# A change to a kernel

A Trainium2 kernel in raw Bass. Each change is traced through the code before it is run; then its result is given, and at the end why.

## The inputs

From the reference program:

~~~python
kernel_name = 'mk_gnn_resnorm_d2_gnn_r32_08b7fe'
_drawn_inputs = setup_inputs
def setup_inputs(seed: int=0):
    np.random.seed(seed)
    _w = jnp.asarray
    def _rec_inputs():
        import jax
        import jax.numpy as jnp
        _gk = jax.random.key(seed)
        x = -0.0002117 + 1 * jax.random.normal(jax.random.fold_in(_gk, 1), (3125, 256), jnp.float32)
        src = jax.random.randint(jax.random.fold_in(_gk, 2), (50000,), 0, 3125, jnp.int32)
        dst = jnp.minimum((3125 * jax.random.uniform(jax.random.fold_in(_gk, 3), (50000,)) ** 2.0).astype(jnp.int32), 99999)
        _o = jnp.argsort(dst, stable=True)
        src = src[_o]
        dst = dst[_o]
        edge_weight = jax.random.uniform(jax.random.fold_in(_gk, 12), (50000,), jnp.float32, 0.0, 1)
        return (x, src, dst, edge_weight)
    x, src, dst, edge_weight = _rec_inputs()
    def _L0_gnn_setup():
        import jax, jax.numpy as jnp
        import numpy as np
        N_NODES = 3125
        N_EDGES = 50000
        IN_FEATS = 256
        OUT_FEATS = 256
        key = jax.random.key(seed)
        k_h, k_norm, k_w, k_b, k_src, k_dst = jax.random.split(key, 6)
        stdv = 1.0 / np.sqrt(OUT_FEATS)
        return {'h': jax.random.normal(k_h, (N_NODES, IN_FEATS), dtype=jnp.float32), 'sym_norm': jax.random.uniform(k_norm, (N_EDGES,), dtype=jnp.float32), 'W': jax.random.uniform(k_w, (IN_FEATS, OUT_FEATS), dtype=jnp.float32, minval=-stdv, maxval=stdv), 'b': jax.random.uniform(k_b, (OUT_FEATS,), dtype=jnp.float32, minval=-stdv, maxval=stdv), 'src': jax.random.randint(k_src, (N_EDGES,), 0, N_NODES, dtype=jnp.int32), 'dst': jax.random.randint(k_dst, (N_EDGES,), 0, N_NODES, dtype=jnp.int32)}
    _L0_gnn_all = _L0_gnn_setup()
    _L0_gnn_in = {k: v for k, v in _L0_gnn_all.items() if k in ('W', 'b')}
    del _L0_gnn_all
    def _L1_gnn_setup():
        import jax, jax.numpy as jnp
        import numpy as np
        N_NODES = 50000
        N_EDGES = 25000
        HIDDEN = 256
        K_HOP = 3
        key = jax.random.key(seed)
        k1, k2, k3, k4 = jax.random.split(key, 4)
        x = jax.random.normal(k1, (N_NODES, HIDDEN), dtype=jnp.float32)
        W = jax.random.normal(k2, (K_HOP, HIDDEN, HIDDEN), dtype=jnp.float32) / jnp.sqrt(HIDDEN).astype(jnp.float32)
        b = jnp.zeros((K_HOP, HIDDEN), dtype=jnp.float32)
        src = jax.random.randint(k3, (N_EDGES,), 0, N_NODES, dtype=jnp.int32)
        dst = jax.random.randint(k4, (N_EDGES,), 0, N_NODES, dtype=jnp.int32)
        return {'x': x, 'W': W, 'b': b, 'src': src, 'dst': dst}
    _L1_gnn_all = _L1_gnn_setup()
    _L1_gnn_in = {k: v for k, v in _L1_gnn_all.items() if k in ('W', 'b')}
    del _L1_gnn_all
    return {'x': x, 'src': src, 'dst': dst, 'edge_weight': edge_weight, 'L0_gnn_W': _L0_gnn_in['W'], 'L0_gnn_b': _L0_gnn_in['b'], 'L1_gnn_W': _L1_gnn_in['W'], 'L1_gnn_b': _L1_gnn_in['b']}
def setup_inputs(seed=0):
    import zlib
    import numpy as np
    out = dict(_drawn_inputs(seed))
    spreads = {'L1_gnn_b': (0.0, 0.1)}
    factors = {'L0_gnn_b': 2.893}
    for name, (base, spread) in spreads.items():
        noise = np.random.default_rng([zlib.crc32(name.encode()), seed]).standard_normal(out[name].shape)
        drawn = base * np.exp(spread * noise) if base else spread * noise
        out[name] = jnp.asarray(drawn.astype(out[name].dtype))
    for name, factor in factors.items():
        out[name] = (out[name] * factor).astype(out[name].dtype)
    return out
~~~

## The kernel

This version passes the check below. Parts that the changes do not touch are left out, as marked.

~~~python
import concourse.bass as bass
from concourse import mybir
from contextlib import ExitStack
F32 = mybir.dt.float32
F16 = mybir.dt.float16
BF16 = mybir.dt.bfloat16
I32 = mybir.dt.int32
ALU = mybir.AluOpType
ACT = mybir.ActivationFunctionType
AX = mybir.AxisListType
P = 128
N, D, E = 3125, 256, 50000
HOPS = 3
NT = -(-N // P)
NLAST = N - (NT - 1) * P
NPAD = NT * P
HALVES = D // P
PARTS = 3
BC = 2
UB = 4
UC = UB * BC
NU = -(-E // (P * UC))
CH = NU * UC
SETS = 2
NPAIRS = NU // 2
assert NU == 2 * NPAIRS + 1
NB = NU * UB
W = 64
WB = 32
WA = 16
ND = 1536
GC = 512
GD = ND // GC
AW = ND + WA
ACCW = NPAD + W
MN = NT * WA
LEAD = 9
DENSE_UNITS = 11
HOP_UNITS = 15
ROW_BLOCKS = 6
FIRST = NU - HOP_UNITS
EVACS = (4, 8, DENSE_UNITS)
CHOOSE = 3
REST = 24
TAILS = {8: (0, 2), 9: (2, 5), 10: (5, 8), 11: (8, 12), 12: (12, 17), 13: (17, 21), 14: (21, REST)}
EARLY_TILES = 8
LATE_UNITS = 12
LOOP_UNITS = NU - LATE_UNITS
LOOP_PAIRS = LOOP_UNITS // 2
assert LOOP_UNITS == 2 * LOOP_PAIRS + 1
LATE_TAILS = {1: (0, 2), 2: (2, 4), 3: (4, 6), 4: (6, 8), 5: (8, 10), 6: (10, 12), 7: (12, 15), 8: (15, 18),
              9: (18, 20), 10: (20, 21), 11: (21, 22)}
LATE_REST = 24
LAG = 3
CHUNKS = -(-E // P)
assert CHUNKS > CH - BC
COUNTED = 3
REST_1 = 22
DEGREES = {6: (0, 8), 10: (8, 16), 11: (16, 19), 12: (19, 21), 13: (21, 22)}
SCALED = [*DEGREES.values(), (REST_1, NT)]
PADU = 2
HEAD = 21
PAD_DST = 8000
EXACT = 256.0
BEHIND = 1
HALF = UB // 2
LINE = 32
def settled(i, b):
    tiles = max([hi for u, (lo, hi) in [*TAILS.items(), *DEGREES.items()] if u <= i], default=0)
    return tiles - 1 if i == HOP_UNITS - 1 and b < HALF else tiles
def needed(u, b):
    late = [hi for i, (lo, hi) in LATE_TAILS.items() if LOOP_UNITS + i <= u + 1]
    return max([settled(u - FIRST, b), *late, (LATE_REST if b >= HALF else LATE_REST - 1) if u == NU - 1 else 0])
def late_tails(i, b):
    lo, hi = LATE_TAILS.get(i, (0, 0))
    return [lo + k for k in range(hi - lo) if k * (2 if hi - lo == 2 else 1) == b]
def tails_in(f, i):
    lo, hi = TAILS.get(i, (0, 0))
    return lo, min(hi, REST_1) if f == 1 else hi
def tails_at(f, i, blocks):
    lo, hi = tails_in(f, i)
    return [lo + k for k in range(hi - lo) if min(k + int(i == DENSE_UNITS), UB - 1) in blocks]
def slots_of(b, u=0):
    return [k for k in range(b * BC, (b + 1) * BC) if u * UC + k < CHUNKS]
NEED_STEPS = [n for n in range(NB) if n == 0 or needed(*divmod(n, UB)) > needed(*divmod(n - 1, UB))]
SPREAD = 16
EPS = 1e-5
def gnn_program(nc, x, src_c, dst_c, wt_c, dst_r, w0, b0, w1, b1, out):
    ctx = ExitStack()
    with ctx:
        def sb(name, shape, dt):
            return ctx.enter_context(nc.sbuf_tensor(name, shape, dt))
        def ps(name, shape):
            return ctx.enter_context(nc.psum_tensor(name, shape, F32))
        def sem(name):
            return ctx.enter_context(nc.semaphore(name))
        cmin_d = nc.dram_tensor("cmin_d", (1, CH), F32).ap()
        stat_d = nc.dram_tensor("stat_d", (3, NB), F32).ap()
        x1_d = nc.dram_tensor("x1_d", (NPAD, D), F32).ap()
        hp_d = [nc.dram_tensor(f"hp_d{i}", (NPAD, PARTS * D), BF16).ap() for i in range(2)]
# ... lines 101 to 109 left out
        KEY, SRCR, LOC, WT, SRCT = range(5)
        srow = sb("srow", [NB // BC, 2 * BC * BC + 3 * BC], F32)
        stat = sb("stat", [P, 3, NB], F32)
        LEAST, BUILT, RANGE = range(3)
# ... lines 114 to 134 left out
        A = sb("A", [P, NT, AW], BF16)
        hp = sb("hp", [P, NT, PARTS, D], BF16)
# ... lines 137 to 142 left out
        IN_ROWS = ROW_BLOCKS * BC * PARTS * D // 2 // D
# ... lines 144 to 148 left out
        def in_hp(shape, dt):
            at[0] = -(-at[0] // LINE) * LINE
            size = 1
            for n in shape[1:]:
                size *= n
            size *= 2 if dt in (F32, I32) else 1
            view = hp_flat[0:shape[0], at[0]:at[0] + size]
            at[0] += size
            return view if dt is BF16 else view.bitcast(dt)
        RD = BC * BC * P
# ... lines 159 to 183 left out
        def row_slot(p, k):
            n = p * UC + k
            return rows_f[:, n * D:n * D + D]
        def row_of(n, k):
            return n % ROW_BLOCKS * BC + k % BC
        norm = sb("norm", [P, 2, NT], F32)
        ring = sb("ring", [P, ACCW], F32)
        indeg = ring[0:1, :]
        viol = sb("viol", [P, 1], F32)
        xp = ring[:, 0:4 * D].rearrange("p (k d) -> p k d", k=4)
        vv = ring[:, 4 * D:8 * D].rearrange("p (k d) -> p k d", k=4)
        xin = ring[:, 8 * D:12 * D].rearrange("p (k d) -> p k d", k=4)
        res = ring[:, 4 * D:12 * D].rearrange("p (k d) -> p k d", k=8)
        xp_mid = edge_mem[:, 0:4 * D].rearrange("p (k d) -> p k d", k=4)
        vv_mid = edge_mem[:, 4 * D:8 * D].rearrange("p (k d) -> p k d", k=4)
        def xp_of(f):
            return xp_mid if 0 < f < HOPS else xp
        def vv_of(f):
            return vv_mid if 0 < f < HOPS else vv
        bst = sb("bst", [P, 4, 6], F32)
        mv = sb("mv", [P, 4, 2], F32)
# ... lines 205 to 211 left out
        def share_bank(f, i):
            return psG if i == 0 else psH
        def share(f, b):
            at = (b % 2) * HALVES * W
            bank = share_bank(f, b // 2) if f or b < 2 else psW[b - 2]
            return bank[:, at:at + HALVES * W].rearrange("p (h d) -> p h d", h=HALVES)
        def share_deg(f, b):
            at = 2 * HALVES * W + (b % 2) * W
            return share_bank(f, b // 2)[0:1, at:at + W]
        s_in = sem("s_in")
        s_inr = sem("s_inr")
        s_src = sem("s_src")
        s_wts = sem("s_wts")
        s_need = sem("s_need")
        s_iota = sem("s_iota")
        s_const = sem("s_const")
        s_hist = sem("s_hist")
        s_srow = sem("s_srow")
        s_sd = sem("s_sd")
        s_cmin = sem("s_cmin")
        s_cbase = sem("s_cbase")
        s_st = sem("s_st")
        s_scal = sem("s_scal")
        s_dve = sem("s_dve")
        s_tick = sem("s_tick")
        s_viol = sem("s_viol")
        s_vsum = sem("s_vsum")
        s_deg = sem("s_deg")
        s_norm = sem("s_norm")
        s_bld = sem("s_bld")
        s_clear = sem("s_clear")
        s_eq = sem("s_eq")
        s_unit = sem("s_unit")
        s_evac = sem("s_evac")
        s_adda = sem("s_adda")
        s_csum = sem("s_csum")
        s_ind = sem("s_ind")
        s_bias = sem("s_bias")
        s_late = sem("s_late")
        s_path = sem("s_path")
        s_turn = sem("s_turn")
        HOP_LANDED = [sem(f"hop_landed{g}") for g in range(ROW_BLOCKS)]
        def landed_by(f, n):
            own = [16 * len(slots_of(m % UB, FIRST + m // UB)) for m in range(n % ROW_BLOCKS, HOP_UNITS * UB, ROW_BLOCKS)]
            return (f - 1) * sum(own) + sum(own[:n // ROW_BLOCKS + 1])
        def phase_sems(f):
            first, last, name = f == 0, f == HOPS, f"f{f}"
            def only(use, what):
                return sem(f"{name}_{what}") if use else None
            return {
                "landed": [[sem(f"{name}_landed{p}_{b}") for b in range(UB)] for p in range(SETS)] if first
                else HOP_LANDED,
                "staged": sem(f"{name}_staged"),
                "hot": sem(f"{name}_hot"),
                "done": sem(f"{name}_done"),
                "added": sem(f"{name}_added"),
                "round": sem(f"{name}_round"),
                "lin": sem(f"{name}_lin"),
                "nrm": sem(f"{name}_nrm"),
                "clear": only(not first, "clear"),
                "degs": only(f == 1, "degs"),
                "dense": only(not first, "dense"),
                "aggr": only(not first, "aggr"),
                "xin": [sem(f"{name}_xin{k}") for k in range(8 if last else 4)] if first or last else None,
                "out": [sem(f"{name}_out{k}") for k in range(4)] if first or last else None,
                "free": only(first or last, "free"),
                "var": only(first or last, "var"),
                "std": only(first or last, "std"),
                "vhi": only(not last, "vhi"),
                "rem": only(not last, "rem"),
                "mid": only(not last, "mid"),
                "low": only(not last, "low"),
                "hpd": only(not last, "hpd"),
            }
        S = [phase_sems(f) for f in range(HOPS + 1)]
        EARLY = {
# ... lines 288 to 294 left out
        LATE = {
# ... lines 296 to 300 left out
        def tile_rows(t):
            return NLAST if t == NT - 1 else P
        def even_parts(t):
            even = tile_rows(t) // SPREAD * SPREAD
            return [r for r in ((0, even), (even, tile_rows(t))) if r[0] < r[1]]
        def rounds_of(eng):
            return eng.value_load(scal[0:1, 0:1], min_val=1, max_val=NPAD // WA + 1)
        def build_pairs_of(eng):
            return eng.value_load(scal[0:1, 1:2], min_val=1, max_val=NPAIRS)
        def loop_pairs_of(eng):
            return eng.value_load(scal[0:1, 2:3], min_val=LOOP_PAIRS, max_val=NPAIRS)
        def loop_units_of(eng):
            return eng.value_load(scal[0:1, 3:4], min_val=LOOP_UNITS - 1, max_val=NU * (NPAD // WA + 1))
        def extra_rounds_of(eng):
            return eng.value_load(scal[0:1, 4:5], min_val=0, max_val=NPAD // WA + 1)
# ... lines 316 to 320 left out
            def pair(m, j, build):
                for p in (1, 0):
                    u = 2 * m + 2 - p
                    use = j * NPAIRS + m if p else j * (NPAIRS + 1) + m + 1
                    unit(u, p, use, j * NU + u, j * nbu + u if build else None, j * (2 * NPAIRS) + u)
# ... lines 326 to 342 left out
        def loop_end(eng):
            return eng.snap(loop_units_of(eng) * UB)
        def free_at(first, q, b):
            return q * UB + UB + b + 1 if first else q * UB + b + 1
        def build_banks(b):
            return [psA[b % 2][:, c * GC:c * GC + MN] for c in range(BC)]
        def col_sum(g):
            return (psA[1][0:1, 0:GC], psA[1][0:1, GC:2 * GC], psH[0:1, 0:GC])[g]
        def lin_bank(f, t):
            if f == 0 and t >= LATE_REST:
                return psW[t % 2][:, 0:D]
            return psA[int(f > 0 and t >= EARLY_TILES)][:, (t % 2) * GC:(t % 2) * GC + D]
        def turned(lo, hi):
            return psA[0][:, GC + lo:GC + hi]
        def psD(g, h):
            return psA[g][:, h * GC:(h + 1) * GC] if g < 2 else psW[h][:, :]
        OPEN0, REST0, CLOSE0 = 7, 8, 6
        PER0 = OPEN0 + REST0 + CLOSE0
        CLEARS = 3
        ADDA = 1 + (UB - 1) * BC
        block = ctx.enter_context(nc.Block())
        @block.sync
        def _(sp):
# ... lines 366 to 381 left out
            for f in range(HOPS + 1):
# ... lines 383 to 387 left out
                def load(t):
                    k, n = t % depth, P if last else tile_rows(t)
                    if t >= depth:
                        sp.wait_ge(s["free"], t - depth + 1)
                    if t == NT - 1 and f == 0:
                        sp.wait_ge(s_const, 2)
                    sp.dma_start(slots[0:n, k, :], source[t * P:t * P + n, :]).then_inc(s["xin"][k], 16)
# ... lines 395 to 397 left out
                for step in range(NT + 3):
                    t = step
                    if (f == 0 or last) and t < NT:
                        if t + depth - 1 < NT:
                            load(t + depth - 1)
                        if f == 0:
                            sp.wait_ge(s["nrm"], t + 1)
                            sp.dma_start(x1_d[t * P:(t + 1) * P, :], xp[:, t % 4, :]).then_inc(s["out"][t % 4], 16)
                        else:
                            sp.wait_ge(s["nrm"], t + 1)
                            for lo, hi in even_parts(t):
                                sp.dma_start(out[t * P + lo:t * P + hi, :],
                                             xp[lo:hi, t % 4, :]).then_inc(s["out"][t % 4], 16)
                    t = step - 3
                    if not last and t >= 0:
                        sp.wait_ge(s["low"], t + 1)
                        sp.dma_start(hp_d[f % 2][t * P:(t + 1) * P, :],
                                     hp[:, t, :, :].rearrange("p k d -> p (k d)")).then_inc(s["hpd"], 16)
                if f == 0 or last:
                    for k in range(4):
# ... lines 418 to 438 left out
            def gather_unit(p, q, j):
                for b in range(UB):
                    pool.wait_ge(S[0]["staged"], (q + SETS * j) * UB + b + 1)
                    pool.sem_inc(s_tick, 1)
                    for c in range(BC):
                        k = b * BC + c
                        at = p * UC + k
                        pool.indirect_dma_start(row_slot(p, k), None, x,
                                                bass.IndirectOffsetOnAxis(ap=stage[:, at:at + 1], axis=0)
                                                ).then_inc(S[0]["landed"][p][b], 16)
# ... lines 449 to 483 left out
                def hop_gather(r, n, k, column):
                    pool.indirect_dma_start(rows[:, row_of(n, k), :], None, hp_d[(f - 1) % 2],
                                            bass.IndirectOffsetOnAxis(ap=column, axis=0)
                                            ).then_inc(r["landed"][n % ROW_BLOCKS], 16)
# ... lines 488 to 509 left out
        def _(act):
            act.wait_ge(s_src, 16)
            nc.scalar.copy(stage[:, :], src[:, 0:SETS * UC]).then_inc(S[0]["staged"], SETS * UB)
            act.wait_ge(s_const, 1)
            nc.scalar.copy(acc[:, :, :].rearrange("p h n -> p (h n)"),
                           zcol[:, 0:1].to_broadcast([P, HALVES * ACCW])).then_inc(S[0]["added"], 1)
            def evacuate(b, n):
                act.wait_ge(s_adda, n * BC + 1)
                for c, bank in enumerate(build_banks(b)):
                    act.wait_ge(s_bld, n * BC + c + 1 + UC)
                    nc.scalar.copy(share_a[:, b * BC + c, :], bank).then_inc(s_evac, 1)
            def stage_block(u, p, b):
                at = p * UC + b * BC
                nc.scalar.copy(stage[:, at:at + BC],
                               src[:, bass.ds(u * UC + b * BC, BC)]).then_inc(S[0]["staged"], 1)
            def first_unit(u, p, use, q, qb, late):
                first = isinstance(u, int)
                for b in range(UB):
                    if b >= BEHIND:
                        stage_next(u, p, q, b - BEHIND)
                    elif not first:
                        stage_next(u - 1, (p - 1) % SETS, q - 1, b + UB - BEHIND)
                    if qb is not None:
                        evacuate(b, qb * UB + b)
                    if b == 0 and not first:
                        columns_of_next(u, p, q)
            def columns_of_next(u, p, q):
                if not isinstance(u, int):
                    act.wait_ge(S[0]["hot"], q * UB)
                nc.scalar.copy(unit_tabs[(p + 1) % SETS][:, :, :].rearrange("p i c -> p (i c)"),
                               edge_mem[:, bass.ds(u * 5 * UC + 5 * UC, 5 * UC)]).then_inc(s_unit, 1)
            def stage_next(u, p, q, b):
                act.wait_ge(S[0]["done"], q * UB + (SETS * UB + b + 1))
                stage_block(u + SETS, p, b)
            def stage_rest(j, loop_groups):
                last = loop_groups * SETS
                for b in range(UB - BEHIND, UB):
                    stage_next(last, 0, j * NU + last, b)
            def clear():
                for bank in (psG, *psW):
                    nc.scalar.copy(bank[:, :], zcol[:, 0:1].to_broadcast([P, GC])).then_inc(s_clear, 1)
            def open_round(j):
                with act.If(j > 0):
                    act.wait_ge(S[0]["round"], j * PER0 + CLOSE0 + 1)
                    act.sem_inc(s_tick, 1)
                    clear()
                    act.wait_ge(S[0]["done"], (j * NU + SETS) * UB)
                    act.wait_ge(S[0]["staged"], j * ((NU + SETS) * UB))
                    act.sem_inc(s_tick, 1)
                    for p in range(SETS):
                        for b in range(UB):
                            stage_block(p, p, b)
                act.wait_ge(s_clear, j * CLEARS + CLEARS)
            def columns_of_first(j):
                act.wait_ge(S[0]["round"], j * PER0 + PER0)
                columns_of_next(0, 0, j * NU)
            clear()
            nc.scalar.copy(A[:, :, :].rearrange("p q d -> p (q d)").bitcast(F32),
                           zcol[:, 0:1].to_broadcast([P, NT * AW // 2])).then_inc(s_adda, 1)
            act.sem_inc(s_adda, ADDA - 1)
            act.sem_inc(s_evac, 2 * BC)
            first_block_loops(act, first_unit, ahead=open_round, after_first=columns_of_first, after_loops=stage_rest)
            act.wait_ge(s_deg, 1)
            nc.scalar.activation(norm[:, 0, :], norm[:, 0, :], ACT.Sqrt).then_inc(s_norm, 1)
            act.wait_ge(s_norm, 1)
            def tail(f, steps):
                s = S[f]
                last = f == HOPS
                xp, vv = xp_of(f), vv_of(f)
                for t in steps:
                    if (f == 0 or last) and t < NT:
                        act.wait_ge(s["var"], t + 1)
                        nc.scalar.activation(sd[:, t % 4:t % 4 + 1], mv[:, t % 4, 1:2], ACT.Sqrt,
                                             bias=epsc[:, 0:1]).then_inc(s["std"], 1)
                    a = t - 1
                    if not last and 0 <= a < NT:
                        act.wait_ge(s["nrm"], a + 1)
                        if a >= 4:
                            act.wait_ge(s["low"], a - 3)
                        scale = norm[:, 0, a:a + 1]
                        nc.scalar.activation(vv[:, a % 4, :], xp[:, a % 4, :], ACT.Relu if f else ACT.Copy,
                                             scale=scale)
                        nc.scalar.activation(hp[:, a, 0, :], xp[:, a % 4, :], ACT.Relu if f else ACT.Copy,
                                             scale=scale).then_inc(s["vhi"], 1)
                    m = t - 2
                    if not last and 0 <= m < NT:
                        act.wait_ge(s["rem"], m + 1)
                        nc.scalar.copy(hp[:, m, 1, :], vv[:, m % 4, :]).then_inc(s["mid"], 1)
                        if f == 0:
                            nc.scalar.copy(acc[:, :, m * P:(m + 1) * P],
                                           zcol[:, 0:1].unsqueeze(2).to_broadcast([P, HALVES, P])
                                           ).then_inc(S[1]["clear"], 1)
            tail(0, range(NT + 2))
            act.wait_ge(s_path, 1)
            extra = extra_rounds_of(act)
            for f in range(1, HOPS + 1):
                s = S[f]
                def stage_early(i, b):
                    nc.scalar.copy(stage[:, b * BC:(b + 1) * BC],
                                   src[:, bass.ds(i * UC + b * BC, BC)]).then_inc(EARLY["staged"], 1)
                with act.If(extra > 0):
                    with act.Fori(0, extra) as j:
                        for b in range(UB):
                            stage_early(0, b)
                        with act.Fori(0, NU) as i:
                            q = extra * ((f - 1) * NU) + j * NU + i
                            for b in range(UB):
                                act.wait_ge(EARLY["landed"][b], (q * 16 + 16) * BC)
                                act.sem_inc(s_tick, 1)
                                stage_early(i + 1, b)
                        act.wait_ge(EARLY["staged"], (extra * ((NU + 1) * (f - 1)) + (j + 1) * (NU + 1)) * UB)
                        act.sem_inc(s_tick, 1)
                for t in range(NT + 2):
                    for g, (lo, hi) in enumerate(SCALED):
                        if f == 1 and lo == t:
                            act.wait_ge(s_deg, g + 2)
                            nc.scalar.activation(norm[:, 1, lo:hi], norm[:, 1, lo:hi], ACT.Sqrt).then_inc(s_norm, 1)
                    tail(f, [t])
        @block.vector
        def _(dve):
            chain = [0]
            def start(ins):
                chain[0] += 1
                ins.then_inc(s_dve, 1)
                return chain[0]
            def link(ins):
                dve.wait_ge(s_dve, start(ins))
            ops = {"ts": nc.vector.tensor_scalar, "tt": nc.vector.tensor_tensor,
                   "stt": nc.vector.scalar_tensor_tensor, "cp": nc.vector.tensor_copy,
                   "red": nc.vector.tensor_reduce, "set": nc.vector.memset,
                   "rec": nc.vector.reciprocal}
            def v(name, *args, **kw):
                link(ops[name](*args, **kw))
            def by_unit(tab):
                return tab[:, :].rearrange("p (u c) -> p u c", c=UC)
            def column(i):
                return edge_tab[:, :, i, :]
            def per_chunk(tab):
                return tab[:, :].unsqueeze(2).to_broadcast([P, NB, BC])
            def per_block(tab):
                return tab[:, :].rearrange("p (b c) -> p b c", c=BC)
# ... lines 651 to 672 left out
            def blocks(tab):
                return tab.rearrange("p (b c) -> p b c", c=BC)
            v("red", chunk_min, rows_v, axis=AX.X, op=ALU.min)
            even = itmp[0:NB // BC, 0:four]
            v("cp", even, chunk_min)
            v("ts", even, even, -2, None, ALU.bitwise_and)
            nc.vector.tensor_copy(chunk_min, even).then_inc(s_srow, 1)
            v("stt", drow[:, :], drow[:, :], float(NPAD), drow[:, :], ALU.is_lt, ALU.mult)
            v("red", chunk_max, rows_v, axis=AX.X, op=ALU.max)
            dve.wait_ge(s_srow, 1)
            v("red", block_min, blocks(chunk_min), axis=AX.X, op=ALU.min)
            v("red", block_range, blocks(chunk_max), axis=AX.X, op=ALU.max)
            v("tt", block_range, block_range, block_min, ALU.subtract)
            v("tt", chunk_max, chunk_max, chunk_min, ALU.subtract)
            v("red", built, blocks(chunk_max), axis=AX.X, op=ALU.max)
            v("ts", built, built, float(W // WA), None, ALU.mult)
            nc.vector.scalar_tensor_tensor(built, block_range, float(W // WB), built, ALU.mult,
                                           ALU.max).then_inc(s_srow, 1)
            dve.wait_ge(s_src, 16)
            dve.wait_ge(s_in, 32)
            v("cp", dst[:, :], dst_i[:, :])
            v("ts", itmp[:, :], src[:, 0:CH], P - 1, None, ALU.bitwise_and)
            v("cp", column(SRCR), by_unit(itmp))
            v("cp", column(WT), by_unit(wt))
# ... lines 697 to 721 left out
            def open_block(j):
                with dve.If(j > 0):
                    first_close(j * NU)
                    run_chain(S[0]["round"], j * PER0, close_first)
                run_chain(S[0]["round"], j * PER0 + CLOSE0, open_first)
                dve.wait_ge(s_clear, j * CLEARS + CLEARS)
                dve.sem_inc(s_tick, 1)
            def plan_late(j):
                run_chain(S[0]["round"], j * PER0 + CLOSE0 + OPEN0, open_rest)
                dve.wait_ge(s_need, len(NEED_STEPS))
                with dve.If(j < 1):
                    for step in plan:
                        link(step())
                    dve.sem_inc(s_scal, 1)
            def run_chain(chained, done, steps):
                for i, make in enumerate(steps):
                    make().then_inc(chained, 1)
                    dve.wait_ge(chained, done + i + 1)
                dve.sem_inc(s_tick, 1)
# ... lines 741 to 743 left out
                def units(tab):
                    return tab[:, cs].rearrange("p (u c) -> p u c", c=UC)
                def by_block(tab):
                    return tab[:, cs].rearrange("p (u b c) -> p u b c", b=UB, c=BC)
# ... lines 748 to 796 left out
            def starts(tab, at, n, most):
                _, regs = nc.values_load_multi_w_load_instructions(
                    tab[0:1, bass.ds(at, n)], engines=[mybir.EngineType.DVE], min_val=0, max_val=most,
                    skip_runtime_bounds_check_because="the starts are clamped to it")
                return regs
            def add_gather(b, gst, q, width):
                dve.wait_ge(S[0]["done"], q * UB + (SETS - 1) * UB + (1 if b < 2 else b) + 1)
                dve.wait_ge(S[0]["added"], q * UB + b + 1)
                win = acc[:, :, bass.ds(gst[b], width)]
                vec.tensor_tensor(win, win, share(0, b)[:, :, 0:width], ALU.add).then_inc(S[0]["added"], 1)
            def add_build(b, c, ast, n):
                dve.wait_ge(s_evac, n * BC + c + 1 + 2 * BC)
                dve.wait_ge(s_adda, n * BC + c + ADDA)
                win = A[:, :, bass.ds(ast[b * BC + c], WA)]
                vec.tensor_tensor(win, win, share_a[:, b * BC + c, :].rearrange("p (q d) -> p q d", d=WA),
                                  ALU.add).then_inc(s_adda, 1)
            def count_late(u, p):
                def spread(tab, n):
                    at = tab[:, bass.ds(u * COUNTED - COUNTED, COUNTED)]
                    return at.unsqueeze(2).to_broadcast([P, COUNTED, n])
                vec.tensor_tensor(hot_l[p][:, :, :], iotr[:, :].unsqueeze(1).to_broadcast([P, COUNTED, P]),
                                  spread(late_r, P), ALU.is_equal)
                vec.tensor_tensor(hot_lq[p][:, :, 0:NT], iotr[:, 0:NT].unsqueeze(1).to_broadcast([P, COUNTED, NT]),
                                  spread(late_q, NT), ALU.is_equal).then_inc(s_late, 1)
            def first_unit(u, p, use, q, qb, late):
# ... lines 822 to 828 left out
                def gather_add(b):
                    if adds:
                        add_gather(b, gst, q, width)
                def build_add(b, c):
                    if builds:
                        add_build(b, c, ast, (qb - 1) * UB + b)
                for b in range(UB):
# ... lines 836 to 840 left out
                    def spread(i, n):
                        return unit_tab[:, i, c0:c0 + BC].unsqueeze(2).to_broadcast([P, BC, n])
# ... lines 843 to 866 left out
                    elif b == 1:
                        build_add(0, 0)
                        gather_add(2)
                        build_add(0, 1)
                        if late is not None:
                            count_late(u, p)
                    elif b == 2:
# ... lines 874 to 877 left out
            def close_build(qb, nbu):
                ast = starts(atab, nbu * UC, UC, ND)
                for b in range(UB):
                    for c in range(BC):
                        add_build(b, c, ast, (qb - 1) * UB + b)
            def first_close(q):
                gst = starts(gtab, NU * UB, UB, NPAD)
                for b in range(UB):
                    add_gather(b, gst, q, W)
# ... lines 887 to 890 left out
            def source_norms():
                dve.wait_ge(s_hist, 1)
                v("ts", norm[:, 0, :], hist, 1.0, None, ALU.max)
                vec.reciprocal(norm[:, 0, :], norm[:, 0, :]).then_inc(s_deg, 1)
                v("red", viol[:, :], hist, axis=AX.X, op=ALU.max)
                vec.tensor_scalar(viol[:, :], viol[:, :], EXACT, None, ALU.is_gt).then_inc(s_viol, 1)
            def first_sparse():
                before = slice(0, FIRST * UB)
                v("tt", bt1[:, before], stat[:, LEAST, before], stat[:, RANGE, before], ALU.add)
                v("red", scf[:, 2:3], bt1[:, before], axis=AX.X, op=ALU.max)
                v("ts", scf[:, 2:3], scf[:, 2:3], float(ND), None, ALU.is_lt)
            def choose_path():
                dve.wait_ge(s_vsum, 1)
                v("ts", thr[:, 1:2], psH[:, P:P + 1], 0.0, None, ALU.is_equal)
                v("ts", thr[:, 0:1], thr[:, 1:2], float(ND), None, ALU.mult)
                v("tt", scf[:, 2:3], scf[:, 2:3], thr[:, 1:2], ALU.mult)
                v("stt", scf[:, 2:3], scf[:, 0:1], 1.0, scf[:, 2:3], ALU.is_equal, ALU.mult)
                v("tt", scf[:, 2:3], scf[:, 2:3], scf[:, 3:4], ALU.mult)
                v("ts", scf[:, 2:3], scf[:, 2:3], -1.0, 1.0, ALU.mult, ALU.add)
                v("tt", scf[:, 2:3], scf[:, 2:3], scf[:, 0:1], ALU.mult)
                vec.tensor_copy(scal[:, 4:5], scf[:, 2:3]).then_inc(s_path, 1)
            def tail(f, steps):
                s = S[f]
                last = f == HOPS
                normed = f == 0 or last
                xp, vv = xp_of(f), vv_of(f)
                for step in steps:
                    t = step
                    if t < NT:
                        k = t % 4
                        dve.wait_ge(s["lin"], t + 1)
                        if t >= 4 and not last:
                            dve.wait_ge(s["vhi"], t - 3)
                        if t >= 4 and normed:
                            dve.wait_ge(s["out"][k], 16 * (t // 4))
                        if f == 0:
                            biased = start(vec.tensor_tensor(xp[:, k, :], lin_bank(0, t), b0s[:, :], ALU.add))
                            dve.wait_ge(s["xin"][k], 16 * (t // 4 + 1))
                            dve.wait_ge(s_dve, biased)
                            vec.scalar_tensor_tensor(xp[:, k, :], xp[:, k, :], 0.0, xin[:, k, :],
                                                     ALU.max, ALU.add).then_inc(s["free"], 1)
                        elif last:
                            for n in range(3) if t == 0 else [t + 2] if t + 2 < NT else []:
                                dve.wait_ge(s["xin"][n % 8], 16 * (n // 8 + 1))
                                vec.tensor_tensor(res[:, n % 8, :], res[:, n % 8, :], b1s[:, HOPS - 1, :],
                                                  ALU.add).then_inc(s_bias, 1)
                            dve.wait_ge(s_bias, t + 1)
                            vec.scalar_tensor_tensor(xp[:, k, :], lin_bank(f, t), norm[:, 1, t:t + 1],
                                                     res[:, t % 8, :], ALU.mult, ALU.add).then_inc(s["free"], 1)
                        else:
                            vec.scalar_tensor_tensor(xp[:, k, :], lin_bank(f, t), norm[:, 1, t:t + 1],
                                                     b1s[:, f - 1, :], ALU.mult, ALU.add).then_inc(s["nrm"], 1)
                    k, kb = t % 4, (t - 1) % 4
                    before = normed and 1 <= t < NT + 1
                    if before:
                        dve.wait_ge(s["std"], t)
                        inverse = start(vec.reciprocal(rs[:, kb:kb + 1], sd[:, kb:kb + 1]))
                    if normed and t < NT:
                        dve.wait_ge(s["free"], t + 1)
                        stats = start(vec.bn_stats(bst[:, k, :], xp[:, k, :]))
                    if before:
                        dve.wait_ge(s_dve, inverse)
                        vec.tensor_scalar(xp[:, kb, :], xp[:, kb, :], mv[:, kb, 0:1], rs[:, kb:kb + 1],
                                          ALU.subtract, ALU.mult).then_inc(s["nrm"], 1)
                    if normed and t < NT:
                        dve.wait_ge(s_dve, stats)
                        vec.bn_aggr(mv[:, k, :], bst[:, k, :]).then_inc(s["var"], 1)
                    t = step - 2
                    if not last and 0 <= t < NT:
                        k = t % 4
                        dve.wait_ge(s["vhi"], t + 1)
                        vec.tensor_tensor(vv[:, k, :], vv[:, k, :], hp[:, t, 0, :],
                                          ALU.subtract).then_inc(s["rem"], 1)
                    t = step - 3
                    if not last and 0 <= t < NT:
                        k = t % 4
                        dve.wait_ge(s["mid"], t + 1)
                        vec.tensor_tensor(hp[:, t, 2, :], vv[:, k, :], hp[:, t, 1, :],
                                          ALU.subtract).then_inc(s["low"], 1)
            select = [
                lambda: vec.tensor_tensor(per_block(dsel), per_block(dst), per_chunk(gbase), ALU.subtract),
                lambda: vec.tensor_scalar(tmp[:, :], dst[:, :], thr[:, 0:1], None, ALU.is_ge),
                lambda: vec.scalar_tensor_tensor(dsel[:, :], dsel[:, :], 1.0, tmp[:, :], ALU.add, ALU.mult),
                lambda: vec.tensor_scalar(dsel[:, :], dsel[:, :], -1.0, None, ALU.add),
                lambda: vec.tensor_copy(gtab[:, UB:UB + NB], gbase[:, :]),
            ]
            reset_gather = [
                lambda: vec.tensor_copy(gbase[:, :], stat[:, LEAST, :])]
            next_gather = [
                lambda: vec.tensor_scalar(gbase[:, :], gbase[:, :], float(W), float(NPAD), ALU.add, ALU.min)]
            park = [lambda: vec.memset(gbase[:, :], float(NPAD))]
            PERH = len(select) + len(next_gather)
            def late_add(i, b, gst):
                n = (1 if b < 2 else b) + 1
                if i == 0:
                    dve.wait_ge(S[0]["done"], end + (2 * UB + n))
                    dve.wait_ge(S[0]["added"], end + (UB + b + 1))
                else:
                    dve.wait_ge(LATE["done"], i * UB - UB + n)
                    dve.wait_ge(LATE["added"], i * UB - UB + b)
                win = acc[:, :, bass.ds(gst[b], W)]
                vec.tensor_tensor(win, win, share(0, b), ALU.add).then_inc(LATE["added"] if i else S[0]["added"], 1)
            for i in range(LATE_UNITS):
                u = LOOP_UNITS + i
                p = u % 2
                if i == 0:
                    gst = starts(gtab, loop_pairs_of(dve) * (2 * UB) + UB, UB, NPAD)
                else:
# ... lines 999 to 1018 left out
                if i == 5:
                    for step in (*reset_gather, *select):
                        link(step())
            gst = starts(late_gtab, LATE_UNITS * UB - UB, UB, NPAD)
            for b in range(UB):
# ... lines 1024 to 1026 left out
            tail(0, range(LATE_REST, NT + 3))
            dve.wait_ge(s_norm, 1)
            dve.wait_ge(s_path, 1)
            extra = extra_rounds_of(dve)
            def hots(r, u, pair):
                at = u * UC + pair * BC
                n = 2 * BC
                vec.tensor_tensor(hot_1[:, pair * BC:pair * BC + n, :],
                                  iotr[:, 0:W].unsqueeze(1).to_broadcast([P, n, W]),
                                  dsel_all[:, bass.ds(at, n)].unsqueeze(2).to_broadcast([P, n, W]),
                                  ALU.is_equal).then_inc(r["hot"], 1)
            def hots_first(r, u):
                for pair in (0, 2):
                    hots(r, u, pair)
            hots_first(S[1], FIRST)
            for k in range(4):
                dve.wait_ge(S[0]["out"][k], 16 * len(range(k, NT, 4)))
            dve.wait_ge(S[0]["low"], NT)
            v("set", indeg[:, ND:], 0.0)
            dve.wait_ge(s_csum, 1)
# ... lines 1047 to 1050 left out
            for f in range(1, HOPS + 1):
                s = S[f]
                def hop_unit(r, u, q, between=None):
                    gst = starts(gtab, u * UB + UB, UB, NPAD)
                    for pair in (0, 2):
                        dve.wait_ge(r["done"], q * UB + UB + pair + 2)
                        for b in (pair, pair + 1):
# ... lines 1058 to 1060 left out
                            if f == 1:
                                dve.wait_ge(r["degs"], q * UB + UB + b)
                                win = indeg[:, bass.ds(gst[b], W)]
                                vec.tensor_tensor(win, win, share_deg(f, b), ALU.add).then_inc(r["degs"], 1)
                        if not isinstance(u, int) or u + 1 < NU:
                            hots(r, u + 1, pair)
                        if between:
                            between(pair)
                def scale(g):
                    lo, hi = SCALED[g]
                    dve.wait_ge(s_turn, g + 1)
                    v("ts", norm[:, 1, lo:hi], turned(lo, hi), 1.0, None, ALU.max)
                    vec.reciprocal(norm[:, 1, lo:hi], norm[:, 1, lo:hi]).then_inc(s_deg, 1)
                def tail_steps(steps):
                    for t in steps:
                        for g, (lo, hi) in enumerate(SCALED):
                            if f == 1 and lo == t:
                                dve.wait_ge(s_norm, g + 2)
                        tail(f, [t])
                def open_adds(r):
                    dve.sem_inc(r["added"], UB)
                    if f == 1:
                        dve.sem_inc(r["degs"], UB)
                def dense_out(g, to):
                    dve.wait_ge(s["added"], to * UB + UB)
                    dve.wait_ge(s["dense"], g + 1)
                    for h in range(HALVES):
                        win = acc[:, h, g * GC:(g + 1) * GC]
                        vec.scalar_tensor_tensor(win, psD(g, h), thr[:, 1:2], win, ALU.mult,
                                                 ALU.add).then_inc(s["aggr"], 1)
                    dve.wait_ge(s["aggr"], (g + 1) * HALVES)
# ... lines 1092 to 1112 left out
                    def between(pair):
                        tail_steps(tails_at(f, i, (UB - 1,) if pair else range(UB - 1)))
                        if f == 1 and pair and i in DEGREES:
                            scale(SCALED.index(DEGREES[i]))
# ... lines 1117 to 1123 left out
        def _(pe):
# ... lines 1125 to 1129 left out
            def first_round(j):
                pe.wait_ge(s_clear, j * CLEARS + CLEARS)
                with pe.If(j > 0):
                    pe.wait_ge(S[0]["added"], j * NU * UB + (UB + 1))
                    pe.sem_inc(s_tick, 1)
            def first_unit(u, p, use, q, qb, late):
                s = S[0]
                first = isinstance(u, int)
                for b in range(UB):
# ... lines 1139 to 1151 left out
                    if not first and b != 1:
                        pe.wait_ge(s["added"], q * UB + (UB - 2 + max(b, 1)))
                    width = W if qb is None else WB
                    for h in range(HALVES):
# ... lines 1156 to 1163 left out
            def lin(f, t, last_step):
                s = S[f]
                if f == 1 and t == 0:
                    pe.wait_ge(s_wts, 64)
                if t >= 2:
                    pe.wait_ge(s["free"] if f in (0, HOPS) else s["nrm"], t - 1)
                for h in range(HALVES):
                    lhs = acc[:, h, t * P:(t + 1) * P]
                    rhs = W1[:, f - 1, h, :] if f else W0[:, h, :]
                    last = mm(lin_bank(f, t), lhs, rhs, start=h == 0, stop=last_step and h == HALVES - 1)
                return last
            def late_block(i, b):
# ... lines 1176 to 1179 left out
                if b != 1 and i == 0:
                    pe.wait_ge(S[0]["added"], end + (2 * UB + max(b, 1) - 2))
                elif b != 1:
                    pe.wait_ge(LATE["added"], i * UB - UB + max(b, 1) + 1)
                for h in range(HALVES):
                    for k in slots:
# ... lines 1186 to 1188 left out
            def column_sums(lo, hi):
                for n in range(lo, hi):
                    g, t = divmod(n, NT)
                    last = mm(col_sum(g), ones_h[:, 0:1], A[:, t, g * GC:(g + 1) * GC],
                              start=t == 0, stop=t == NT - 1)
                return last
# ... lines 1195 to 1225 left out
            for f in range(1, HOPS + 1):
# ... lines 1227 to 1249 left out
                def gather_unit(r, q, e):
                    landed = pe.snap((q * 16 + 16) * BC)
                    for b in range(UB):
                        gather_block(r, q, e, b, landed)
                def dense_tile(n):
                    g, t = divmod(n, NT)
                    if g == 0:
                        pe.wait_ge(prev["low"], t + 1)
                    if n == NT and f == 1:
                        pe.wait_ge(s_ind, 1)
                    if n == NT and f > 1:
                        pe.wait_ge(prev["nrm"], NT)
                    if n == (GD - 1) * NT and f == 1:
                        pe.wait_ge(prev["free"], NT)
# ... lines 1264 to 1284 left out
                def turn(g):
                    lo, hi = SCALED[g]
                    for t in range(lo, hi):
                        last = mm(turned(t, t + 1), indeg[:, t * P:(t + 1) * P], ones[0:1, 0:1], start=True, stop=True)
                    last.then_inc(s_turn, 1)
                for i in range(HOP_UNITS):
# ... lines 1291 to 1305 left out
                    if f == 1 and i in DEGREES:
                        if i < DENSE_UNITS - 1:
                            pe.wait_ge(s["aggr"], HALVES)
                        else:
                            pe.wait_ge(s["nrm"], EARLY_TILES)
                        pe.wait_ge(s["degs"], i * UB + UB)
                        turn(SCALED.index(DEGREES[i]))
# ... lines 1313 to 1318 left out
def kernel(x, src, dst, edge_weight, L0_gnn_W, L0_gnn_b, L1_gnn_W, L1_gnn_b):
# ... lines 1320 to 1322 left out
    def padded(a, fill):
        return np.concatenate([np.asarray(a), np.full(CH * P - E, fill, np.asarray(a).dtype)])
    def columns(a):
        return np.ascontiguousarray(a.reshape(CH, P).T)
# ... lines 1327 to 1339 left out
    ins = [nc.dram_tensor(k + "_in", a.shape, mybir.dt.from_np(a.dtype), kind="ExternalInput").ap()
           for k, a in arrays.items()]
    out = nc.dram_tensor("out_0", (N, D), F32, kind="ExternalOutput").ap()
# ... lines 1343 to 1346 left out
~~~

## The check

Each version is built for the chip and then run in the instruction-level simulator with its race detector on. The run must end, and the outputs must be finite and agree with the reference within bounds. A version can fail by a data race, a semaphore race, a deadlock, NaN or inf, wrong values, a read of memory that it has not written, or a refusal by the build. The simulator fills memory that was never written with NaN and refuses most reads of bytes that still belong to an earlier tile.

## Change 1, to the kernel above

~~~diff
--- before.py
+++ after.py
@@ -250,6 +250,7 @@
         s_late = sem("s_late")
         s_path = sem("s_path")
         s_turn = sem("s_turn")
+        s_end = sem("s_end")
         HOP_LANDED = [sem(f"hop_landed{g}") for g in range(ROW_BLOCKS)]
         def landed_by(f, n):
             own = [16 * len(slots_of(m % UB, FIRST + m // UB)) for m in range(n % ROW_BLOCKS, HOP_UNITS * UB, ROW_BLOCKS)]
@@ -587,14 +588,16 @@
                         if a >= 4:
                             act.wait_ge(s["low"], a - 3)
                         scale = norm[:, 0, a:a + 1]
-                        nc.scalar.activation(vv[:, a % 4, :], xp[:, a % 4, :], ACT.Relu if f else ACT.Copy,
-                                             scale=scale)
+                        if a < NT - 1:
+                            nc.scalar.activation(vv[:, a % 4, :], xp[:, a % 4, :], ACT.Relu if f else ACT.Copy,
+                                                 scale=scale)
                         nc.scalar.activation(hp[:, a, 0, :], xp[:, a % 4, :], ACT.Relu if f else ACT.Copy,
                                              scale=scale).then_inc(s["vhi"], 1)
                     m = t - 2
                     if not last and 0 <= m < NT:
                         act.wait_ge(s["rem"], m + 1)
-                        nc.scalar.copy(hp[:, m, 1, :], vv[:, m % 4, :]).then_inc(s["mid"], 1)
+                        if m < NT - 1:
+                            nc.scalar.copy(hp[:, m, 1, :], vv[:, m % 4, :]).then_inc(s["mid"], 1)
                         if f == 0:
                             nc.scalar.copy(acc[:, :, m * P:(m + 1) * P],
                                            zcol[:, 0:1].unsqueeze(2).to_broadcast([P, HALVES, P])
@@ -955,16 +958,30 @@
                     if normed and t < NT:
                         dve.wait_ge(s_dve, stats)
                         vec.bn_aggr(mv[:, k, :], bst[:, k, :]).then_inc(s["var"], 1)
+                    if not last and step == NT:
+                        k = (NT - 1) % 4
+                        dve.wait_ge(s_norm, 1)
+                        dve.wait_ge(s["nrm"], NT)
+                        dve.wait_ge(s["low"], NT - 4)
+                        v("ts", vv[:, k, :], xp[:, k, :], norm[:, 0, NT - 1:NT], 0.0 if f else None, ALU.mult,
+                          *([ALU.max] if f else []))
                     t = step - 2
                     if not last and 0 <= t < NT:
                         k = t % 4
                         dve.wait_ge(s["vhi"], t + 1)
+                        if t == NT - 1:
+                            vec.tensor_tensor(hp[:, t, 1, :], vv[:, k, :], hp[:, t, 0, :],
+                                              ALU.subtract).then_inc(s_end, 1)
                         vec.tensor_tensor(vv[:, k, :], vv[:, k, :], hp[:, t, 0, :],
                                           ALU.subtract).then_inc(s["rem"], 1)
                     t = step - 3
                     if not last and 0 <= t < NT:
                         k = t % 4
-                        dve.wait_ge(s["mid"], t + 1)
+                        if t < NT - 1:
+                            dve.wait_ge(s["mid"], t + 1)
+                        else:
+                            dve.wait_ge(s_end, f + 1)
+                            dve.wait_ge(s["rem"], t + 1)
                         vec.tensor_tensor(hp[:, t, 2, :], vv[:, k, :], hp[:, t, 1, :],
                                           ALU.subtract).then_inc(s["low"], 1)
             select = [
~~~

### Trace

1. Hunks in order.
 - A semaphore `s_end` is added.
 - ACT `tail`: the `vv[:, a % 4, :]` activation is skipped for a = NT-1. The `hp[:, a, 0, :]` activation with its `vhi` increment stays.
 - ACT `tail`: the copy to `hp[:, m, 1, :]`, with its `mid` increment, is skipped for m = NT-1. The `acc` clear stays.
 - DVE `tail`, step NT: waits on `s_norm`, `nrm` and `low`, then a linked tensor_scalar from `xp` into `vv`.
 - DVE, t = NT-1: a new subtract into `hp[:, t, 1, :]` increments `s_end`, ahead of the `rem` subtract.
 - DVE, last `low`: the `mid` wait becomes waits on `s_end` >= f+1 and `rem` >= t+1.

2. Numbers: N = 3125, NT = 25, the last tile is 24, and its slot is 24 % 4 = 0. The changed code runs for f = 0, 1, 2; all of it sits under `not last`.

3. Semaphore space. The printed names give 32 singles, 6 in `HOP_LANDED`, and phase sets of 31, 16, 15 and 25. That is 125, plus the partly hidden `EARLY` and `LATE`. The Trainium skill's overview gives the 256 on the core, of which some are reserved; one more is a small step. The total cannot be formed exactly from the printed lines.

4. Does the new tensor_scalar run exactly once per phase, with its waits already satisfiable? For f = 0, DVE runs `tail(0, range(LATE_REST, NT + 3))`, which is steps 24 to 27, so step 25 occurs once. For f = 1, 2 the call for the remaining steps is left out, but the original `low` of tile 24 needs step 27, and steps go in order through `tail(f, [t])`.
 - `nrm` >= 25: for f = 0 the `before` branch of step 25 stands earlier in the same step and makes the 25th increment. For f = 1, 2 the step-24 scalar_tensor_tensor makes it.
 - `low` >= 21: tile 20 increments at step 23, so that value is already issued.
 - `s_norm` >= 1: ACT raises it before `tail(0, ...)`, after `s_deg` >= 1.
 None of the three waits on something later in DVE's own queue.

5. Who touched slot 0 of `vv` last? Tile 20: ACT wrote it (`vhi` 21), DVE subtracted in place (`rem` 21), ACT read it for part 1 (`mid` 21), DVE read it for part 2 (`low` 21). DVE waited `mid` >= 21 before that last read, and now waits `low` >= 21. All four accesses precede the new write. ACT no longer writes this slot for tile 24, so there is no second writer.

6. Inputs of the new operation. `xp[:, 0, :]` for tile 24 is finished by the instruction carrying `nrm` 25, so the same-engine read-after-write, which the VectorE page calls unsafe without a semaphore, is covered by a wait. `norm[:, 0, 24:25]` comes from the ACT Sqrt with `s_norm` 1. Both are fp32 in SBUF; a [P, 1] pointer with an immediate 0.0 is a legal scalar pair. The argument order matches `v("ts", ..., -1.0, 1.0, ALU.mult, ALU.add)` elsewhere.

7. Is the value the same? ACT computed Copy or Relu of scale * xp. DVE computes xp * norm, and for f > 0 the maximum with 0.0. The results agree in value. ACT still makes `hp` part 0 from the same product, rounded to bf16.

8. Chain count. `v` goes through `start`, which raises `chain[0]` and `s_dve` together. Could `s_dve` be off if the step sits under a runtime If? For f = 0 the printed call is at top level, where `start` was used before. For f = 1, 2 the visible neighbours `scale` and `tail_steps` are called from the `between` of the same unrolled unit, and `scale` also uses `v`. The enclosing line for the last steps is left out.

9. Step 26, t = 24. DVE waits `vhi` >= 25, so ACT's part 0 has landed and ACT's read of `xp` is done. The operation writing `vv` was linked at step 25. The new subtract reads `vv` and part 0 and writes part 1 as bf16. The next subtract writes `vv` in place with no wait between. Is that a race? It is a write after a read on one in-order queue, over the same access pattern: the Trainium skill's VectorE page says the following operation starts once the pipe has emptied unless it is not held. Even an early start likely trails the stream here, since the second operation must read each element before writing it, behind the first operation's reads of the same elements, though the page does not say so. The strict hazard named there is read-after-write, which does not occur here: the second operation does not read part 1.

10. Step 27. `s_end` receives one increment per phase: 1, 2, 3 for f = 0, 1, 2, and the wait asks f+1 = 1, 2, 3. Each is one DVE increment, ordered by the previous wait. `rem` >= 25 covers the in-place `vv`. So part 2 = `vv` remainder minus part 1, both complete. Part 1 is the bf16 rounding of vv - part 0, exactly what the ACT copy of the remainder gave.

11. Consumers of part 1. SP waits `low` >= 25 before storing `hp[:, 24, :, :]`; PE's `dense_tile` waits `prev["low"]` >= t+1. The `low` instruction was issued after waits on `vhi` 25 (part 0) and `s_end` (part 1), so all three parts are covered.

12. Earlier owners of `hp[:, 24, 1, :]`: previous-phase matmul reads, the previous `hpd` DMA, and in phase 0 possible tables from `in_hp`. ACT was formerly the writer, after DVE's `nrm` and `rem`. DVE has itself waited for `nrm` >= 25 at step 25, and `vhi` 25 adds ACT's own past. `lin` >= 25 also puts PE's earlier matmuls behind it, because the TensorE page says they complete in program order.

13. What did the removed `mid` 25 wait carry besides part 1? It ordered ACT's last read of `vv` before DVE reuses `ring` in `v("set", indeg[:, ND:], 0.0)`, columns from 1536, inside `vv` (1024 to 2047). That ACT read is gone. The read of tile 23 is covered by `mid` >= 24 at step 26. The wait also covered the `acc` clear of tile 23, but never that of tile 24; clears have `S[1]["clear"]`, so a sound reader must already wait there for 25. For f = 2 following f = 1, `vv_mid` slot 0 is rewritten by ACT after the new phase's `nrm` 1, issued by DVE after its `low` 25.

14. Does anyone else wait on `mid` reaching 25? Printed lines show only the DVE wait, now limited to t < 24. Hidden lines cannot be judged. ACT's wait `rem` >= 25 before the `acc` clear is still met, since the `rem` increment stays.

15. Weighing. Counts agree, no cycle appears, and values are preserved. The riskiest new access is DVE's write of `vv[:, 0, :]` in place of ACT's, closed by `dve.wait_ge(s["low"], NT - 4)`; next is the part-1 write, closed for its readers by `dve.wait_ge(s_end, f + 1)`. The residual doubt lies in unseen waits on `mid` and in the unlinked in-place subtract. The forecast is a pass.

Verdict before the run: it passes the check (chance of passing: 87 in 100).

### Result

The version passed the check.

## Why change 1 passed

A near version failed with a semaphore race:

~~~text
SemaphoreRace: DVE (I-6606) waits for semaphore $166 f0_mid >= 24, which can be met by DVE (I-6603) (incremented it to 24) and also by Activation (I-3500) (incremented it to 25): on hardware the wait may pass after either.
~~~

From that version to this one:

~~~diff
--- before.py
+++ after.py
@@ -251,4 +251,5 @@
         s_path = sem("s_path")
         s_turn = sem("s_turn")
+        s_end = sem("s_end")
         HOP_LANDED = [sem(f"hop_landed{g}") for g in range(ROW_BLOCKS)]
         def landed_by(f, n):
@@ -971,5 +972,5 @@
                         if t == NT - 1:
                             vec.tensor_tensor(hp[:, t, 1, :], vv[:, k, :], hp[:, t, 0, :],
-                                              ALU.subtract).then_inc(s["mid"], 1)
+                                              ALU.subtract).then_inc(s_end, 1)
                         vec.tensor_tensor(vv[:, k, :], vv[:, k, :], hp[:, t, 0, :],
                                           ALU.subtract).then_inc(s["rem"], 1)
@@ -977,6 +978,8 @@
                     if not last and 0 <= t < NT:
                         k = t % 4
-                        dve.wait_ge(s["mid"], t + 1)
-                        if t == NT - 1:
+                        if t < NT - 1:
+                            dve.wait_ge(s["mid"], t + 1)
+                        else:
+                            dve.wait_ge(s_end, f + 1)
                             dve.wait_ge(s["rem"], t + 1)
                         vec.tensor_tensor(hp[:, t, 2, :], vv[:, k, :], hp[:, t, 1, :],
~~~

The easiest place to break was the hand-over of part 1 of tile 24 from ACT to DVE. At DVE step 26 the new subtract for tile 24 stands before the wait `s["mid"] >= 24` that guards tile 23. Had both engines raised `mid`, DVE's own increment could stand in for ACT's copy of tile 23.

The near version did that with `.then_inc(s["mid"], 1)`. Its message says `f0_mid >= 24` can be met by DVE's increment to 24 or by Activation's to 25. Likely I-6603 is the tile-24 subtract and I-3500 is ACT's tile-23 copy. An early pass would let the tile-23 part-2 subtract read `hp[:, 23, 1, :]` before ACT wrote it (not run).

In this version ACT is the only printed incrementer of `mid`, and `if m < NT - 1` gives it 24 increments per phase. DVE raises `s_end` once per phase and waits `s_end >= f + 1`, that is 1, 2, 3. `rem >= 25` orders the in-place remainder.

The new write of `vv` slot 0 is closed by `low >= NT - 4` = 21, and the product matches ACT's. The deciding rule, that an increment which a wait did not count races with it when it can stand in for one that the wait counted and is ordered after neither the wait nor the increments that the wait counted, fits the message.

The trace in hindsight. Step 10 decided it, with step 14's note that the `mid` wait is "now limited to t < 24"; neither spells out that a shared `mid` would let DVE's tile-24 increment stand in for ACT's tile 23.

Step 13 is loose: it ties the lost `mid` 25 wait to the memset of "columns from 1536, inside `vv` (1024 to 2047)". The memset covers columns 1536 to 3263, which takes in slots 2 and 3 of `vv` (1536 to 2047), but the dropped ACT read was slot 0, columns 1024 to 1279, which it does not touch.

Steps 3, 4, 8, 12 and 14 rest partly on left-out lines. The pass settles, for the simulator, the doubts about unseen `mid` waits and the unlinked in-place subtract; it settles nothing about the chip.

To carry over. When one producer of a counted semaphore moves to another engine, check that the new engine's increment is ordered after each wait on that same semaphore meant for the old engine's earlier item, or after the increments that such a wait counts; a separate semaphore with its own count removes the ambiguity.
